# A change to a kernel

A Trainium2 kernel in Tile for eight cores. Each change is traced through the code before it is run; then its result is given, and at the end why.

## The inputs

From the reference program:

~~~python
kernel_name = 'mk_conv_preact_d2_conv_nhwc256_r2_d50e73'
~~~

The reference program's inputs, by name, type and shape, before any split over the cores:

~~~text
x: bfloat16 [32, 56, 56, 128]
L0_conv_qkv_weight: bfloat16 [384, 128]
L0_conv_qkv_bias: bfloat16 [384]
L0_conv_proj_weight: bfloat16 [128, 128]
L0_conv_proj_bias: bfloat16 [128]
L0_conv_rel_pos_table: bfloat16 [169, 8]
L1_conv_w: bfloat16 [3, 3, 128, 128]
L1_conv_pruning_mask: bfloat16 [1152, 128]
~~~

## The kernel

This version passes the check below.

~~~python
import ml_dtypes
import numpy as np
from concourse import bass, mybir
from concourse.libnrt import PhysicalAddress
from concourse.replica_groups import get_dma_mask_from_physical, logical_to_physical_core_id
BF = mybir.dt.bfloat16
F32 = mybir.dt.float32
ACTF = mybir.ActivationFunctionType
ALU = mybir.AluOpType
NI = 4
SC = 2.0 ** 20
LIM = (2.0 ** 66, 2.0 ** 14, 2.0 ** 12 * SC)
def input_shard_spec():
    return {"x": (("core_a", "core_b", "hbm"), None, None, None)}
def _consts():
    even = np.zeros((128, 2), np.float32)
    for p in range(128):
        even[p, (p // 16) % 2] = 1.0
    avg = np.zeros((128, 128), np.float32)
    for p in range(128):
        g = p // 4
        avg[p, 4 * g:4 * g + 4] = 0.25
    mask = np.zeros((128, 2, 4, 49), np.float32)
    lab = lambda i, last: (1 if i < 4 else 2) if last else 0
    for var in range(2):
        for pair in range(4):
            for w in range(2):
                wj = 2 * pair + w
                l = np.array([3 * lab(r, var == 1) + lab(c, wj == 7) for r in range(7) for c in range(7)])
                mask[64 * w:64 * w + 49, var, pair, :] = np.where(l[:, None] != l[None, :], -100.0, 0.0)
    ones = np.zeros((128, 2, 32), np.float32)
    ones[:, 0, :16] = 1.0 / SC
    ones[:, 1, 16:] = 1.0 / SC
    sel = np.zeros((85, 128), np.float32)
    for w in range(2):
        for m in range(49):
            sel[(6 - m // 7) * 13 + 6 - m % 7, 64 * w + m] = 1.0
    hm = np.zeros((128, 8), np.float32)
    for p in range(128):
        hm[p, p // 16] = 1.0
    even = np.concatenate([even, hm], 1)
    return even, avg, mask.reshape(128, -1), ones.reshape(128, -1), sel
def kernel(tc, ins, outs):
    nc = tc.nc
    out = outs[0]
    x = ins["x"]
    V, S, T, G, SP = nc.vector, nc.scalar, nc.tensor, nc.gpsimd, nc.sync
    even, avg_, mask_, ones_, sel_ = _consts()
    cb_d = nc.inline_tensor(np.concatenate([np.eye(128, dtype=np.float32), ones_, mask_], 1).astype(ml_dtypes.bfloat16), name="c_bf")
    cf_d = nc.inline_tensor(np.concatenate([avg_, even], 1).astype(np.float32), name="c_f")
    mn_d = nc.inline_tensor(np.stack([mask_.reshape(128, 2, 4, 49)[64 * w:64 * w + 49, v, p] for v in range(2) for w, p in ((0, 0), (1, 3))], 1).reshape(49, -1).astype(ml_dtypes.bfloat16), name="c_mn")
    land2 = [nc.dram_tensor(f"land2_{i}", (8, 7, 112, 512), BF) for i in range(NI)]
    sel_d = nc.inline_tensor(sel_.astype(ml_dtypes.bfloat16), name="c_sel")
    chunks = [(i, b0, b1) for i in range(2) for b0, b1 in ((0, 2), (2, 4), (4, 6), (6, 7))] + [(2, b, b + 1) for b in range(7)] + [(3, b, b + 1) for b in range(7)]
    land = [nc.dram_tensor(f"land{k}", (8, b1 - b0, 112, 512), BF) for k, (i, b0, b1) in enumerate(chunks) if i < 2 or (i == 2 and b0 < 3)]
    WORD = [7, 0, 1, 2, 3, 4, 5, 6]
    NB = 8 * NI
    from contextlib import ExitStack
    ctx = ExitStack()
    with ctx:
        cst = ctx.enter_context(tc.tile_pool(name="cst", bufs=1))
        wk = ctx.enter_context(tc.tile_pool(name="wk", bufs=2))
        sm = ctx.enter_context(tc.tile_pool(name="sm", bufs=4))
        ps_s = ctx.enter_context(tc.tile_pool(name="ps_s", bufs=1, space=bass.MemoryType.PSUM))
        ps_o = ctx.enter_context(tc.tile_pool(name="ps_o", bufs=1, space=bass.MemoryType.PSUM))
        ps_m = ctx.enter_context(tc.tile_pool(name="ps_m", bufs=2, space=bass.MemoryType.PSUM))
        sps = [ps_s.tile([128, 2, 512], F32, name=f"sp{h}") for h in range(2)]
        for t in sps:
            V.memset(t[:], 0.0)
        mm = lambda: ps_m.tile([128, 512], F32, name="mm")
        xT = [cst.tile([128, 3136], BF, name=f"xT{i}") for i in range(NI)]
        NXW = 4
        xw = [cst.tile([128, 8, 64], BF, name=f"xw{i}") for i in range(NXW)]
        x1 = xT
        xh = [cst.tile([128, 58, 60], BF, name=f"xh{i}") for i in range(2)]
        ob = [cst.tile([112, 7, 512], BF, name=f"ob{i}") for i in range(2)] * 2
        vE = [cst.tile([128, 4, 4, 32], BF, name=f"vE{i}") for i in range(3)]
        vO = [cst.tile([128, 4, 4, 32], BF, name=f"vO{i}") for i in range(3)]
        lsb = {k: cst.tile([112, 7, 512], BF, name=f"lsb{k}") for k, (i, b0, b1) in enumerate(chunks) if i == 3 or (i == 2 and b0 >= 3)}
        cb = cst.tile([128, 128 + 64 + 392], BF, name="cb")
        cf = cst.tile([128, 138], F32, name="cf")
        pT0 = cst.tile([128, 128], BF, name="pT0")
        wT = cst.tile([128, 384], BF, name="wT")
        pT = cst.tile([128, 128], BF, name="pT")
        tabr = cst.tile([85, 85, 8], BF, name="tabr")
        selb = cst.tile([85, 128], BF, name="selb")
        qkvb = cst.tile([128, 3], BF, name="qkvb")
        prb = cst.tile([128, 1], BF, name="prb")
        w_s = cst.tile([128, 9, 128], BF, name="w_s")
        m_s = cst.tile([128, 9, 128], BF, name="m_s")
        kw = cst.tile([128, 9, 128], BF, name="kw")
        epst = cst.tile([128, 1], F32, name="epst")
        tiny = cst.tile([128, 1], F32, name="tiny")
        accs = cst.tile([128, 98], F32, name="accs")
        mine = cst.tile([128, 16], F32, name="mine")
        every = cst.tile([128, 8, 16], F32, name="every")
        flag = cst.tile([1, 1], mybir.dt.int32, name="flag")
        brelN = cst.tile([49, 8, 49], BF, name="brelN")
        maskN = cst.tile([49, 4, 49], BF, name="maskN")
        onesf = cst.tile([128, 128], F32, name="onesf")
        for r0, r1 in ((0, 32), (32, 56)):
            SP.dma_start_transpose(out=xT[0][:, 56 * r0:56 * r1], in_=x[0, r0:r1].rearrange("r c h -> (r c) h"))
        S.dma_start(out=cf[:], in_=cf_d[:])
        S.dma_start(out=cb[:], in_=cb_d[:])
        S.dma_start(out=selb[:], in_=sel_d[:])
        tt = ins["L0_conv_rel_pos_table"][:, :]
        S.dma_start(out=tabr[:].rearrange("p k h -> p (k h)"), in_=bass.AP(tensor=tt.tensor, offset=tt.offset, ap=[[8, 85], [1, 680]]))
        S.preload_act_table_set("natural_log_exp_and_others")
        G.dma_start(out=qkvb[:], in_=ins["L0_conv_qkv_bias"].rearrange("(t p) -> p t", p=128))
        G.dma_start(out=prb[:], in_=ins["L0_conv_proj_bias"].rearrange("(p t) -> p t", t=1))
        SP.dma_start_transpose(out=wT[:], in_=ins["L0_conv_qkv_weight"][:, :])
        SP.dma_start_transpose(out=pT0[:], in_=ins["L0_conv_proj_weight"][:, :])
        for i in range(1, NI):
            SP.dma_start_transpose(out=xT[i][:, :], in_=x[i].rearrange("r c h -> (r c) h"))
        SP.dma_start(out=w_s[:], in_=ins["L1_conv_w"].rearrange("a b i o -> i (a b) o"))
        SP.dma_start(out=m_s[:], in_=ins["L1_conv_pruning_mask"].rearrange("(t i) o -> i t o", i=128))
        V.memset(epst[:], 1e-5)
        V.memset(tiny[:], 2.0 ** -58)
        V.memset(accs[:], 0.0)
        for t in xw:
            V.memset(t[:], 0.0)
        for t in vE + vO:
            V.memset(t[:], 0.0)
        ident = cb[:, 0:128]
        onesb = cb[:, 128:192].rearrange("p (a b) -> p a b", a=2)
        maskt = cb[:, 192:584].rearrange("p (a b c) -> p a b c", a=2, b=4)
        avg = cf[:, 0:128]
        evm = cf[:, 128:130]
        hmk = cf[:, 130:138]
        biasT = cst.tile([128, 2, 4, 4, 2, 49], BF, name="biasT")
        brel = cst.tile([128, 8, 49], BF, name="brel")
        def bias_setup():
            V.tensor_scalar(out=pT[:], in0=pT0[:], scalar1=1.0 / SC, scalar2=None, op0=ALU.mult)
            pbias = mm()
            T.matmul(pbias[:, :392].rearrange("p (h r c) -> p h r c", h=8, r=7), selb[:],
                     bass.AP(tensor=tabr[:].tensor, offset=tabr[:].offset, ap=[list(tabr[:].ap[0]), [1, 8], [104, 7], [8, 7]]), start=True, stop=True)
            S.copy(out=brel[:].rearrange("p h n -> p (h n)"), in_=pbias[:, :392])
        def bias_var(var):
            for par in range(2):
                G.tensor_tensor(out=biasT[:, var, :, :, par, :], in0=maskt[:, var].unsqueeze(1).to_broadcast([128, 4, 4, 49]),
                                in1=brel[:, par::2, :].unsqueeze(2).to_broadcast([128, 4, 4, 49]), op=ALU.add)
        def bias_exp(var):
            bv = biasT[:, var].rearrange("p a b c d -> p (a b c d)")
            S.activation(out=bv, in_=bv, func=ACTF.Exp, accum_out=accs[:, 64 + var:65 + var])
        sc9 = cst.tile([128, 128], F32, name="sc9")
        scb = cst.tile([128, 128], BF, name="scb")
        def conv_w1():
            G.memset(onesf[:], 1.0 / 1152.0)
            for t in xh:
                G.memset(t[:, 0, :], 0.0)
                G.memset(t[:, 57, :], 0.0)
                G.memset(t[:, 1:57, 0:2], 0.0)
                G.memset(t[:, 1:57, 58:60], 0.0)
            V.tensor_reduce(out=sc9[:], in_=w_s[:].rearrange("p t o -> p o t"), axis=mybir.AxisListType.X, op=ALU.add, apply_absolute_value=True)
            S.activation(out=kw[:], in_=w_s[:], func=ACTF.Sign)
        def conv_w2():
            pss = mm()
            T.matmul(pss[:, :128], onesf[:], sc9[:], start=True, stop=True)
            V.tensor_copy(out=scb[:], in_=pss[:, :128])
        def conv_w3():
            V.tensor_tensor(out=kw[:], in0=kw[:], in1=m_s[:], op=ALU.mult)
            V.tensor_tensor(out=kw[:], in0=kw[:], in1=scb[:].unsqueeze(1).to_broadcast([128, 9, 128]), op=ALU.mult)
        stt = {}
        def bn_piece(key, src, k):
            if key not in stt:
                stt[key] = sm.tile([128, 7, 6], F32, name="st" + key[0], tag="st" + key[0])
            V.bn_stats(out=stt[key][:, k, :], in_=src[:, 448 * k:448 * k + 448])
        def bn_fin(key):
            mv = sm.tile([128, 2], F32, name="mv")
            V.bn_aggr(out=mv[:], in_=stt[key][:])
            me = sm.tile([128, 2], F32, name="me")
            V.tensor_copy(out=me[:, 0:1], in_=mv[:, 0:1])
            V.scalar_tensor_tensor(out=me[:, 1:2], in0=mv[:, 0:1], scalar=mv[:, 0:1], in1=mv[:, 1:2], op0=ALU.mult, op1=ALU.add)
            return me
        def gstat(me):
            pg = mm()
            T.matmul(pg[:, 0:2], avg, me[:], start=True, stop=True)
            gm = sm.tile([128, 2], F32, name="gm")
            V.tensor_copy(out=gm[:], in_=pg[:, 0:2])
            nm2 = sm.tile([128, 1], F32, name="nm2")
            V.tensor_scalar(out=nm2[:], in0=gm[:, 0:1], scalar1=gm[:, 0:1], scalar2=-1.0, op0=ALU.mult, op1=ALU.mult)
            V.tensor_scalar(out=nm2[:], in0=nm2[:], scalar1=gm[:, 1:2], scalar2=0.0, op0=ALU.add, op1=ALU.max)
            rs = sm.tile([128, 1], F32, name="rs")
            S.activation(out=rs[:], in_=nm2[:], func=ACTF.Ln, bias=epst[:])
            S.activation(out=rs[:], in_=rs[:], func=ACTF.Exp, scale=-0.5)
            return gm, rs
        def hilo(src, name):
            t = sm.tile([128, 2], BF, name=name)
            V.tensor_copy(out=t[:, 0:1], in_=src)
            V.tensor_tensor(out=t[:, 1:2], in0=src, in1=t[:, 0:1], op=ALU.subtract)
            return t
        prm, wfs = {}, {}
        tmp = {}
        def prep_a(i):
            tmp[i] = bn_fin("a%d" % i)
        def prep_b(i):
            tmp[i] = gstat(tmp[i])
        def prep_b2(i):
            gm, rs = tmp[i]
            wf = cst.tile([128, 384], BF, name=f"wf{i % 2}", tag=f"wf{i % 2}")
            V.tensor_scalar(out=wf[:, 0:128], in0=wT[:, 0:128], scalar1=rs[:], scalar2=0.25, op0=ALU.mult, op1=ALU.mult)
            V.tensor_scalar(out=wf[:, 128:384], in0=wT[:, 128:384], scalar1=rs[:], scalar2=None, op0=ALU.mult)
            wfs[i] = wf
            tmp[i] = (wf, hilo(gm[:, 0:1], "mh"))
        def prep_c(i):
            wf, mh = tmp[i]
            pq = mm()
            T.matmul(pq[:, 0:2], wf[:, 0:128], mh[:], start=True, stop=True)
            T.matmul(pq[:, 2:4], wf[:, 256:384], mh[:], start=True, stop=True)
            pc = sm.tile([128, 4], F32, name="pc")
            V.tensor_copy(out=pc[:], in_=pq[:, 0:4])
            tmp[i] = (wf, pc)
        def prep_c2(i):
            wf, pc = tmp[i]
            qb = sm.tile([128, 1], F32, name="qb")
            V.scalar_tensor_tensor(out=qb[:], in0=qkvb[:, 0:1], scalar=0.25, in1=pc[:, 0:1], op0=ALU.mult, op1=ALU.subtract)
            V.tensor_tensor(out=qb[:], in0=qb[:], in1=pc[:, 1:2], op=ALU.subtract)
            pb = sm.tile([128, 1], F32, name="pb")
            prm[i] = (wf, qb, pb)
        def prep_c3(i):
            wf, pc = tmp[i]
            vb = sm.tile([128, 1], F32, name="vb")
            V.scalar_tensor_tensor(out=vb[:], in0=qkvb[:, 2:3], scalar=pc[:, 2:3], in1=pc[:, 3:4], op0=ALU.subtract, op1=ALU.subtract)
            tmp[i] = hilo(vb[:], "vh")
        def prep_d(i):
            pp = mm()
            T.matmul(pp[:, 0:2], pT[:], tmp[i][:], start=True, stop=True)
            pb = prm[i][2]
            V.tensor_reduce(out=pb[:], in_=pp[:, 0:2], axis=mybir.AxisListType.X, op=ALU.add)
            V.scalar_tensor_tensor(out=pb[:], in0=pb[:], scalar=SC, in1=prb[:], op0=ALU.mult, op1=ALU.add)
        qes, kts, ptd, ond, lts = {}, {}, {}, {}, {}
        def xwin(n):
            i, wi = n // 8, WORD[n % 8]
            d = xw[n % NXW][:, :, 0:49].rearrange("p w (r c) -> p w r c", r=7)
            s = xT[i][:].rearrange("p (r c) -> p r c", r=56)
            rows = [(0, 7, 7 * wi + 3)] if wi < 7 else [(0, 4, 52), (4, 7, 0)]
            for r0, r1, a in rows:
                sr = s[:, a:a + r1 - r0]
                G.tensor_copy(out=d[:, 0:7, r0:r1], in_=sr[:, :, 3:52].rearrange("p r (w c) -> p w r c", c=7))
                G.tensor_copy(out=d[:, 7, r0:r1, 0:4], in_=sr[:, :, 52:56])
                G.tensor_copy(out=d[:, 7, r0:r1, 4:7], in_=sr[:, :, 0:3])
        def stage_q(n):
            wf, qb, pb = prm[n // 8]
            pq = sps[0][:, 0, :]
            T.matmul(pq[:, :392].rearrange("p (w n) -> p w n", w=8), wf[:, 0:128], xw[n % NXW][:, :, 0:49], start=True, stop=True)
            qe = wk.tile([128, 2, 392], BF, name="qe")
            V.scalar_tensor_tensor(out=qe[:], in0=pq[:, :392].unsqueeze(1).to_broadcast([128, 2, 392]), scalar=qb[:],
                                   in1=evm.unsqueeze(2).to_broadcast([128, 2, 392]), op0=ALU.add, op1=ALU.mult)
            qes[n] = qe
        def stage_k(n):
            wf = wfs[n // 8]
            pk = sps[1][:, 0, :]
            T.matmul(pk[:, :392].rearrange("p (w n) -> p w n", w=8), wf[:, 128:256], xw[n % NXW][:, :, 0:49], start=True, stop=True)
            kt = wk.tile([128, 392], BF, name="kt")
            S.copy(out=kt[:], in_=pk[:, :392])
            kts[n] = kt
        def stage_v(n):
            wf = wfs[n // 8]
            pv = mm()
            for pr in range(4):
                T.matmul(pv[:, pr * 128:(pr + 1) * 128], xw[n % NXW][:, 2 * pr:2 * pr + 2, :].rearrange("p a s -> p (a s)"), wf[:, 256:384], start=True, stop=True)
            ve, vo = vE[n % 3], vO[n % 3]
            pvv = pv[:].rearrange("p (a q d) -> p a q d", q=2, d=16)
            cp = S.copy
            cp(out=ve[:].rearrange("p a h e -> p (a h) e")[:, :, 0:16], in_=pvv[:, :, 0, :])
            cp(out=vo[:].rearrange("p a h e -> p (a h) e")[:, :, 16:32], in_=pvv[:, :, 1, :])
        def stage_s(n):
            qe, kt = qes[n], kts[n]
            for pr in range(4):
                for hp in range(4):
                    for w in range(2):
                        wn = 2 * pr + w
                        T.matmul(sps[hp // 2][64 * w:64 * w + 49, hp % 2, pr * 98:(pr + 1) * 98].rearrange("p (a n) -> p a n", a=2), kt[32 * hp:32 * hp + 32, wn * 49:wn * 49 + 49],
                                 qe[32 * hp:32 * hp + 32, :, wn * 49:wn * 49 + 49], start=True, stop=True, skip_group_check=True)
        def stage_x(n, half):
            sp = sps[half]
            pe = wk.tile([128, 2, 4, 2, 49], BF, name="pe", bufs=3)
            S.activation(out=pe[:113].rearrange("p h a b c -> p h (a b c)"), in_=sp[:113, :, :392], func=ACTF.Exp, accum_out=accs[:113, 2 * n + half:2 * n + half + 1])
            ptd[n, half] = pe
        def mult(n, half, pr=(0, 4), eng=None):
            var = 1 if WORD[n % 8] == 7 else 0
            if pr[0] == 0:
                ptd[n, half] = ptd[n, half], wk.tile([128, 2, 4, 2, 49], BF, name="pt", bufs=5)
            pe, pt = ptd[n, half]
            f = (lambda t: t.rearrange("p h a b c -> p (h a b c)")) if pr == (0, 4) else (lambda t: t[:, :, pr[0]:pr[1]].rearrange("p h a b c -> p h (a b c)"))
            if eng is None:
                eng = V if n == NB - 1 or (half and n not in cv and (n % 2 == 0 or n > 9)) else G
            eng.tensor_tensor(out=f(pt[:113]), in0=f(pe[:113]), in1=f(biasT[:113, var, 2 * half:2 * half + 2]), op=ALU.mult)
            if pr[1] == 4:
                ptd[n, half] = pt
        def stage_o(n, od=None):
            ve, vo = vE[n % 3], vO[n % 3]
            od = ps_o.tile([128, 2, 512], F32, name="od") if od is None else od
            for par in range(2):
                for hp in range(4):
                    for w in range(2):
                        T.matmul(od[32 * hp:32 * hp + 32, w, 256:452].rearrange("p (a n) -> p a n", a=4), onesb[64 * w:64 * w + 49, par, :],
                                 ptd[n, hp // 2][64 * w:64 * w + 49, hp % 2, :, par, :], start=(par == 0), stop=(par == 1), skip_group_check=True)
            for pr in range(4):
                for par in range(2):
                    for hp in range(4):
                        for w in range(2):
                            T.matmul(od[32 * hp:32 * hp + 32, w, pr * 49:pr * 49 + 49], (ve, vo)[par][64 * w:64 * w + 49, pr, hp, :],
                                     ptd[n, hp // 2][64 * w:64 * w + 49, hp % 2, pr, par, :], start=(par == 0), stop=(par == 1), skip_group_check=True)
            lts[n] = od
        def stage_ln(n):
            od = lts[n]
            lt = wk.tile([128, 2, 196], F32, name="lt")
            S.activation(out=lt[:], in_=od[:, :, 256:452], func=ACTF.Ln, bias=tiny[:])
            lts[n] = (lt, od)
        def stage_e(n):
            if type(lts[n]) is not tuple:
                stage_ln(n)
            lt, od = lts[n]
            S.activation(out=lt[:], in_=lt[:], func=ACTF.Exp, scale=-1.0, accum_out=accs[:, 66 + n:67 + n])
        def stage_n(n):
            lt, od = lts.pop(n)
            on = wk.tile([128, 8, 49], BF, name="on")
            V.tensor_tensor(out=on[:].rearrange("p (a w) n -> p w a n", w=2), in0=od[:, :, 0:196].rearrange("p w (a n) -> p w a n", a=4),
                            in1=lt[:].rearrange("p w (a n) -> p w a n", a=4), op=ALU.mult)
            ond[n] = on
        pjs = {}
        def stage_p(n, add=True):
            pj = mm()
            pv = pj[:, :392].rearrange("p (r c) -> p r c", r=7)
            ov = ond[n][:].rearrange("p w (r c) -> p w r c", r=7)
            T.matmul(pv[:, :, 3:52].rearrange("p r (w c) -> p r w c", c=7), pT[:], ov[:, 0:7].rearrange("p w r c -> p r w c"), start=True, stop=True)
            T.matmul(pv[:, :, 52:56], pT[:], ov[:, 7, :, 0:4], start=True, stop=True)
            T.matmul(pv[:, :, 0:3], pT[:], ov[:, 7, :, 4:7], start=True, stop=True)
            pjs[n] = pj
            if add:
                x1_add(n)
        def x1_add(n):
            i, wi = n // 8, WORD[n % 8]
            pb, pj = prm[i][2], pjs.pop(n)
            for r0, r1, d in [(0, 7, 7 * wi + 3)] if wi < 7 else [(0, 4, 52), (4, 7, 0)]:
                sl = slice(56 * d, 56 * (d + r1 - r0))
                V.scalar_tensor_tensor(out=x1[i][:, sl], in0=pj[:, 56 * r0:56 * r1], scalar=pb[:], in1=xT[i][:, sl], op0=ALU.add, op1=ALU.add)
        def stage_bn(n):
            i, wi = n // 8, WORD[n % 8]
            if n % 8 == 0:
                stt["b%d" % i] = sm.tile([128, 9, 6], F32, name="stb", tag="stb")
            for k, r0, r1 in [(wi, 7 * wi + 3, 7 * wi + 10)] if wi < 7 else [(7, 52, 56), (8, 0, 3)]:
                V.bn_stats(out=stt["b%d" % i][:, k, :], in_=x1[i][:, 56 * r0:56 * r1])
        def gn2_a(i):
            tmp["g", i] = bn_fin("b%d" % i)
        def gn2_b(i):
            tmp["g", i] = gstat(tmp["g", i])
        def gn2_c(i, parts=((0, 18), (18, 56))):
            gm, rs = tmp["g", i]
            nb = sm.tile([128, 1], F32, name="nb")
            V.tensor_scalar(out=nb[:], in0=gm[:, 0:1], scalar1=rs[:], scalar2=-1.0, op0=ALU.mult, op1=ALU.mult)
            for r0, r1 in parts:
                V.tensor_scalar(out=xh[xsel[i]][:, 1 + r0:1 + r1, 2:58], in0=x1[i][:, 56 * r0:56 * r1].rearrange("p (r c) -> p r c", c=56), scalar1=rs[:], scalar2=nb[:], op0=ALU.mult, op1=ALU.add)
        ys, pcs, xsel = {}, {}, [0, 1, 0, 1]
        def conv1(i, b, t0=0, t1=9, bank=None):
            if t0 == 0:
                pcs[i, b] = mm() if bank is None else bank
            pc = pcs[i, b]
            h = xh[xsel[i]]
            for t in range(t0, t1):
                T.matmul(pc[:, :448].rearrange("p (r c) -> p r c", r=8), kw[:, t, :], h[:, 8 * b + t // 3:8 * b + t // 3 + 8, 1 + t % 3:57 + t % 3], start=(t == 0), stop=(t == 8))
        def conv_add(i, b):
            pc = pcs.pop((i, b))
            y = wk.tile([128, 448], BF, name="y")
            V.tensor_tensor(out=y[:], in0=pc[:, :448], in1=x1[i][:, 448 * b:448 * b + 448], op=ALU.add)
            ys[i, b] = y
        def conv2(i, b, spare=False):
            if spare:
                pt_ = sps[1][:112, 1, 0:256].bitcast(BF).rearrange("p (j c) -> p j c", j=4)
            else:
                pt_ = ps_m.tile([112, 4, 128], BF, name="mmt", tag="mm")[:]
            for j in range(4):
                T.transpose(out=pt_[:, j, :], in_=ys[i, b][:, j:j + 445:4], identity=ident)
            (V.tensor_copy if spare else S.copy)(out=ob[i][:, b, :], in_=pt_.rearrange("p j c -> p (j c)"))
        cbox = []
        def send(k):
            i, b0, b1 = chunks[k] if k < len(chunks) else (k - len(chunks) - 1, 0, 7)
            land_k = None if k in lsb else land[k] if k < len(chunks) else land2[i]
            src = ob[i][:, b0:b1, :]
            ov = lambda img: out[img, 8 * b0:8 * b1].rearrange("r c f -> (r c f)").rearrange("(b p f) -> p b f", p=112, f=512)
            for arm in tc.SwitchCoreId([mybir.EngineType.Pool, mybir.EngineType.SP], n=128):
                rank = arm.logical % 8
                base = arm.logical - rank
                dphys = logical_to_physical_core_id(base)
                dphys = getattr(dphys, "phys", dphys)
                if rank == 0:
                    cbox[0].wait_entry_barrier(synchronizes=[lsb[k][:] if k in lsb else land_k[:]])
                    SP.dma_start(out=ov(i), in_=src)
                    inc = 0
                    for r in range(1, 8):
                        sp_ = logical_to_physical_core_id(base + r)
                        sp_ = getattr(sp_, "phys", sp_)
                        inc += bin(get_dma_mask_from_physical(sp_, dphys)).count("1")
                    cbox[0].wait_inc(cbox[0].sems[k], inc, acquire=[lsb[k][:] if k in lsb else land_k[:]])
                    dst = out[:, 8 * b0:8 * b1].rearrange("(k i) r c f -> i k (r c f)", i=NI)[i, 1:8]
                    if k not in lsb:
                        SP.dma_start(out=dst, in_=land_k[1:8].rearrange("k b p f -> k (b p f)"))
                    else:
                        SP.dma_start(out=dst.rearrange("k (p f) -> p k f", f=512), in_=lsb[k][:])
                else:
                    pa = PhysicalAddress.from_phys(dphys, node_id=arm.node_id_4)
                    cbox[0].remote_dma(land_k[rank].rearrange("b p f -> p b f") if k not in lsb else lsb[k][:, rank - 1, :], src if k not in lsb else ob[i][:, b0, :], remote_sem=cbox[0].sems[k], pid=pa.pnc, routing_id=pa.rid,
                                  dma_engine_mask=get_dma_mask_from_physical(int(arm) % 128, dphys))
        ck = {(i, b1): k for k, (i, b0, b1) in enumerate(chunks)}
        def flag_send():
            okt = sm.tile([128, 98], F32, name="okt")
            for a, b, lim in ((0, 64, LIM[0]), (64, 66, LIM[1]), (66, 98, LIM[2])):
                V.tensor_scalar(out=okt[:, a:b], in0=accs[:, a:b], scalar1=lim, scalar2=None, op0=ALU.is_le)
            okm = sm.tile([128, 1], F32, name="okm")
            V.tensor_reduce(out=okm[:], in_=okt[:], axis=mybir.AxisListType.X, op=ALU.min)
            V.tensor_copy(out=mine[:], in_=okm[:].to_broadcast([128, 16]))
            cc = cbox[0]
            cc.remote_dma_broadcast_einops(every[:], mine[:], remote_sem=cc.sems[len(chunks)], repeat="R p f -> S p R f")
            cc.wait_inc(cc.sems[len(chunks)], 16, acquire=[every[:]])
        def flag_min():
            tmp["f"] = sm.tile([128, 1], F32, name="okm")
            V.tensor_reduce(out=tmp["f"][:], in_=every[:], axis=mybir.AxisListType.XY, op=ALU.min)
        def flag_mm():
            okm, pf = tmp["f"], mm()
            T.matmul(pf[0:1, 0:1], okm[:], onesf[:, 0:1], start=True, stop=True)
            tmp["f"] = pf
        def flag_out():
            V.tensor_scalar(out=flag[:], in0=tmp["f"][0:1, 0:1], scalar1=-1152.0, scalar2=128.0, op0=ALU.mult, op1=ALU.add)
        def slow_image(i):
            xtok = lsb[max(lsb)][:].rearrange("p a f -> p (a f)").rearrange("p (t c) -> p t c", c=128)
            SP.dma_start(out=xtok, in_=x[i].rearrange("r c h -> (r c) h").rearrange("(t p) h -> p t h", p=112))
            for t4 in range(7):
                pt_ = ps_m.tile([128, 4, 128], BF, name="mmx", tag="mm")
                for j in range(4):
                    T.transpose(out=pt_[:, j, 0:112], in_=xtok[:, 4 * t4 + j, :], identity=ident[:112, :112])
                V.tensor_copy(out=xT[i][:, 448 * t4:448 * t4 + 448].rearrange("p (j t) -> p j t", j=4), in_=pt_[:, :, 0:112])
            stt.pop("a%d" % i)
            stt.pop("b%d" % i)
            for k in range(7):
                bn_piece("a%d" % i, xT[i], k)
            for f in (prep_a, prep_b, prep_b2, prep_c, prep_c2, prep_c3, prep_d):
                f(i)
            wf, qb, pb = prm[i]
            qm = xh[1][:].rearrange("p r c -> p (r c)")[:, 0:3136].rearrange("p (h n) -> p h n", h=8)
            vm = w_s[:49, 0:8, :]
            wa = w_s[:49]
            vd = bass.AP(tensor=wa.tensor, offset=wa.offset, ap=[list(wa.ap[0]), [144, 8], [1, 16]])
            for n in range(8 * i, 8 * i + 8):
                wi = WORD[n % 8]
                xwin(n)
                pq = sps[0][:, 0, :]
                T.matmul(pq[:, :392].rearrange("p (w n) -> p w n", w=8), wf[:, 0:128], xw[n % NXW][:, :, 0:49], start=True, stop=True)
                for h in range(8):
                    V.tensor_scalar(out=qm[:, h, :], in0=pq[:, :392], scalar1=qb[:], scalar2=hmk[:, h:h + 1], op0=ALU.add, op1=ALU.mult)
                stage_k(n)
                kt = kts[n]
                on = wk.tile([128, 8, 49], BF, name="on")
                for w in range(8):
                    sp = sps[0][:49, 1, 0:392].rearrange("p (h m) -> p h m", h=8)
                    for h in range(8):
                        T.matmul(sp[:, h], qm[:, h, 49 * w:49 * w + 49], kt[:, 49 * w:49 * w + 49], start=True, stop=True)
                    sf_ = wk.tile([128, 2, 196], F32, name="lt")
                    sf = sf_[:49].rearrange("p a b -> p (a b)").rearrange("p (h m) -> p h m", h=8)
                    V.tensor_tensor(out=sf, in0=sp, in1=brelN[:], op=ALU.add)
                    V.tensor_tensor(out=sf, in0=sf, in1=maskN[:, 2 * (wi == 7) + (w == 7), :].unsqueeze(1).to_broadcast([49, 8, 49]), op=ALU.add)
                    mx = sm.tile([49, 8], F32, name="mx")
                    V.tensor_reduce(out=mx[:], in_=sf, axis=mybir.AxisListType.X, op=ALU.max)
                    V.tensor_tensor(out=sf, in0=sf, in1=mx[:].unsqueeze(2).to_broadcast([49, 8, 49]), op=ALU.subtract)
                    S.activation(out=sf, in_=sf, func=ACTF.Exp)
                    dn = sm.tile([49, 8], F32, name="dn")
                    V.tensor_reduce(out=dn[:], in_=sf, axis=mybir.AxisListType.X, op=ALU.add)
                    V.reciprocal(out=dn[:], in_=dn[:])
                    V.tensor_scalar(out=dn[:], in0=dn[:], scalar1=SC, scalar2=None, op0=ALU.mult)
                    p_ = wk.tile([128, 2, 4, 2, 49], BF, name="pe", bufs=3)
                    p = p_[:49, 0].rearrange("p a b c -> p (a b) c")
                    V.tensor_tensor(out=p, in0=sf, in1=dn[:].unsqueeze(2).to_broadcast([49, 8, 49]), op=ALU.mult)
                    px = ps_m.tile([128, 4, 128], BF, name="mmx", tag="mm")
                    pxv = px[:49].rearrange("p a b -> p (a b)")[:, 0:400].rearrange("p (h n) -> p h n", h=8)[:, :, 0:49]
                    for h in range(8):
                        T.transpose(out=pxv[:, h], in_=p[:, h], identity=ident[:49, :49])
                    q_ = wk.tile([128, 2, 4, 2, 49], BF, name="pt", bufs=5)
                    pq_ = q_[:49, 0].rearrange("p a b c -> p (a b) c")
                    V.tensor_copy(out=pq_, in_=pxv)
                    pv = sps[1][:49, 0, 0:128]
                    T.matmul(pv, xw[n % NXW][:, w, 0:49], wf[:, 256:384], start=True, stop=True)
                    V.tensor_copy(out=vd, in_=pv.rearrange("p (h d) -> p h d", h=8))
                    po = sps[1][:, 1, 0:49]
                    for h in range(8):
                        T.matmul(po, vm[:, h, :], pq_[:, h], start=(h == 0), stop=(h == 7))
                    V.tensor_copy(out=on[:, w, :], in_=po)
                ond[n] = on
                stage_p(n)
            for k in range(7):
                bn_piece("b%d" % i, x1[i], k)
            gn2_a(i)
            gn2_b(i)
            gn2_c(i)
            for b in range(7):
                conv1(i, b)
                conv_add(i, b)
                conv2(i, b)
            send(len(chunks) + 1 + i)
        def slow():
            for i in range(NI):
                xsel[i] = 0
            SP.dma_start(out=maskN[:].rearrange("p a b -> p (a b)"), in_=mn_d[:])
            px = ps_m.tile([128, 4, 128], BF, name="mmx", tag="mm")
            pxv = px[:49].rearrange("p a b -> p (a b)")[:, 0:400].rearrange("p (h n) -> p h n", h=8)[:, :, 0:49]
            for h in range(8):
                T.transpose(out=pxv[:, h], in_=brel[:49, h, :], identity=ident[:49, :49])
            V.tensor_copy(out=brelN[:], in_=pxv)
            V.memset(w_s[:], 0.0)
            for i in range(NI):
                slow_image(i)
        early, late = {}, {}
        first = {1: [0, 0, 1, 1, 2, 3, 4], 2: list(range(6, 13)), 3: list(range(13, 20))}
        for i in range(1, NI):
            b = 8 * (i - 1)
            for k in range(7):
                late.setdefault(first[i][k], []).append(lambda i=i, k=k: bn_piece("a%d" % i, xT[i][:], k))
            late.setdefault(b + 4, []).append(lambda i=i: prep_a(i))
            early.setdefault(b + 5, []).append(lambda i=i: prep_b(i))
            late.setdefault(b + 5, []).append(lambda i=i: prep_b2(i))
            early.setdefault(b + 6, []).append(lambda i=i: prep_c(i))
            late.setdefault(b + 6, []).extend([lambda i=i: prep_c2(i), lambda i=i: prep_c3(i)])
            early.setdefault(b + 7, []).append(lambda i=i: prep_d(i))
        late.setdefault(5, []).append(conv_w1)
        late.setdefault(6, []).append(conv_w2)
        late.setdefault(7, []).append(conv_w3)
        cv = {8 * i + 10 + b: (i, b) for i in range(NI - 1) for b in range(7)}
        for n in (31, 32):
            cv.pop(n)
        E = mybir.EngineType
        with tc.manual_schedule(engines={E.PE, E.Activation, E.DVE, E.Pool}):
            for k in range(7):
                bn_piece("a0", xT[0], k)
            prep_a(0)
            xwin(0)
            bias_setup()
            bias_var(1)
            bias_var(0)
            xwin(1)
            prep_b(0)
            prep_b2(0)
            bias_exp(1)
            stage_k(0)
            prep_c(0)
            prep_c2(0)
            stage_q(0)
            stage_v(0)
            prep_c3(0)
            prep_d(0)
        late.setdefault(0, []).append(lambda: bias_exp(0))
        pend = []
        tq = []
        E = mybir.EngineType
        def flush(spare=False):
            if tq:
                c = tq.pop(0)
                conv2(*c, spare)
                if (c[0], c[1] + 1) in ck:
                    pend.append(ck[c[0], c[1] + 1])
        def bn(n):
            stage_bn(n)
            if n % 8 == 7:
                gn2_a(n // 8)
        with tc.manual_schedule(engines={E.PE, E.Activation, E.DVE, E.Pool}):
            for n in range(NB - 1):
                if n == 2:
                    cbox.append(ctx.enter_context(tc.collective(replica_groups=[list(range(8))], shared_outs=[l[:] for l in land] + [l[:] for l in lsb.values()] + [l[:] for l in land2] + [every[:]], sems=len(chunks) + 1 + NI)))
                if n + 2 < NB:
                    xwin(n + 2)
                stage_s(n)
                if n % 8 == 1 and n > 8:
                    stage_p(n - 2)
                    stage_bn(n - 2)
                    stage_x(n, 0)
                    mult(n, 0)
                    stage_x(n, 1)
                    stage_o(n - 1)
                    mult(n, 1)
                    while pend:
                        send(pend.pop(0))
                    gn2_a(n // 8 - 1)
                    stage_q(n + 1)
                    stage_ln(n - 1)
                    stage_k(n + 1)
                    stage_e(n - 1)
                    gn2_b(n // 8 - 1)
                    stage_n(n - 1)
                    flush()
                    stage_v(n + 1)
                    gn2_c(n // 8 - 1)
                    for f in late.get(n, []):
                        f()
                    continue
                stage_x(n, 0)
                mult(n, 0)
                stage_x(n, 1)
                if n >= 1:
                    stage_o(n - 1)
                if n >= 2:
                    stage_p(n - 2)
                mult(n, 1, (0, 3) if n in cv else (0, 4))
                while pend:
                    send(pend.pop(0))
                if n >= 2 and n in cv and n % 8 != 1:
                    bn(n - 2)
                for f in early.get(n, []):
                    f()
                if n in cv:
                    conv1(*cv[n], 0, 4)
                if n + 1 < NB:
                    stage_q(n + 1)
                    if n in cv:
                        mult(n, 1, (3, 4), V)
                    if n >= 1:
                        stage_ln(n - 1)
                    stage_k(n + 1)
                if n >= 1:
                    stage_e(n - 1)
                if n in cv and n + 1 < NB:
                    stage_v(n + 1)
                if n in cv:
                    conv1(*cv[n], 4, 6)
                    flush(True)
                    conv1(*cv[n], 6, 9)
                if n not in cv:
                    flush(True)
                if n >= 1:
                    stage_n(n - 1)
                if n >= 2 and n not in cv and n % 8 != 1:
                    bn(n - 2)
                if n in cv:
                    conv_add(*cv[n])
                if n + 1 < NB and n not in cv:
                    stage_v(n + 1)
                flush(True)
                if n in cv:
                    tq.append(cv[n])
                for f in late.get(n, []):
                    f()
            n = NB - 1
            stage_s(n)
            stage_x(n, 0)
            mult(n, 0)
            stage_x(n, 1)
            stage_o(n - 1)
            stage_e(n - 1)
            stage_p(n - 2, False)
            conv2(*tq.pop(0))
            pend.append(ck[2, 5])
            conv1(2, 5, 0, 6, bank=sps[0][:, 0, :])
            mult(n, 1)
            x1_add(n - 2)
            bn(n - 2)
            while pend:
                send(pend.pop(0))
            stage_o(n, sps[1])
            stage_n(n - 1)
            stage_e(n)
            stage_p(n - 1)
            conv1(2, 5, 6, 9)
            od = ps_o.tile([128, 2, 512], F32, name="od")
            stage_n(n)
            bn(n - 1)
            stage_p(n)
            bn(n)
            conv1(2, 6, 0, 6, bank=od[:, 0, :])
            conv_add(2, 5)
            gn2_b(NI - 1)
            conv1(2, 6, 6, 9)
            conv2(2, 5)
            send(ck[2, 6])
            gn2_c(NI - 1, ((0, 9), (9, 25), (25, 56)))
            conv_add(2, 6)
            tq.append((2, 6))
            banks = [sps[1][:, 0, :], sps[0][:, 0, :], od[:, 0, :]]
            for b in range(7):
                if b == 1:
                    flag_send()
                conv1(NI - 1, b, bank=banks[b % 3])
                flush()
                if b == 4:
                    flag_mm()
                conv_add(NI - 1, b)
                if b == 3:
                    flag_min()
                if b == 4:
                    flag_out()
                tq.append((NI - 1, b))
                while pend:
                    send(pend.pop(0))
            flush()
            send(pend.pop(0))
        bad = nc.values_load(flag[0:1, 0:1], min_val=0, max_val=128)
        with tc.If(bad > 0):
            slow()
~~~

## The check

Each version is built for the chip and then run in the instruction-level simulator with its race detector on. The run must end, and the outputs must be finite and agree with the reference within bounds. A version can fail by a data race, a semaphore race, a deadlock, NaN or inf, wrong values, a read of memory that it has not written, or a refusal by the build. The simulator fills memory that was never written with NaN and refuses most reads of bytes that still belong to an earlier tile. Tile gives a tile its slot at its first write; tiles of one tag take their slots in the order in which the code first writes them, while other ready work may be reordered; a deadlock over slots is found when the kernel is built.

## Change 1, to the kernel above

~~~diff
--- before.py
+++ after.py
@@ -91,7 +91,7 @@
         kw = cst.tile([128, 9, 128], BF, name="kw")
         epst = cst.tile([128, 1], F32, name="epst")
         tiny = cst.tile([128, 1], F32, name="tiny")
-        accs = cst.tile([128, 98], F32, name="accs")
+        accs = cst.tile([128, 99], F32, name="accs")
         mine = cst.tile([128, 16], F32, name="mine")
         every = cst.tile([128, 8, 16], F32, name="every")
         flag = cst.tile([1, 1], mybir.dt.int32, name="flag")
@@ -139,9 +139,11 @@
             for par in range(2):
                 G.tensor_tensor(out=biasT[:, var, :, :, par, :], in0=maskt[:, var].unsqueeze(1).to_broadcast([128, 4, 4, 49]),
                                 in1=brel[:, par::2, :].unsqueeze(2).to_broadcast([128, 4, 4, 49]), op=ALU.add)
-        def bias_exp(var):
-            bv = biasT[:, var].rearrange("p a b c d -> p (a b c d)")
-            S.activation(out=bv, in_=bv, func=ACTF.Exp, accum_out=accs[:, 64 + var:65 + var])
+        def bias_exp(var, half=None):
+            bv = biasT[:, var] if half is None else biasT[:, var, 2 * half:2 * half + 2]
+            bv = bv.rearrange("p a b c d -> p (a b c d)")
+            k = 98 if half else 64 + var
+            S.activation(out=bv, in_=bv, func=ACTF.Exp, accum_out=accs[:, k:k + 1])
         sc9 = cst.tile([128, 128], F32, name="sc9")
         scb = cst.tile([128, 128], BF, name="scb")
         def conv_w1():
@@ -284,7 +286,7 @@
             pe, pt = ptd[n, half]
             f = (lambda t: t.rearrange("p h a b c -> p (h a b c)")) if pr == (0, 4) else (lambda t: t[:, :, pr[0]:pr[1]].rearrange("p h a b c -> p h (a b c)"))
             if eng is None:
-                eng = V if n == NB - 1 or (half and n not in cv and (n % 2 == 0 or n > 9)) else G
+                eng = V if n == NB - 1 or (half and n not in cv) else G
             eng.tensor_tensor(out=f(pt[:113]), in0=f(pe[:113]), in1=f(biasT[:113, var, 2 * half:2 * half + 2]), op=ALU.mult)
             if pr[1] == 4:
                 ptd[n, half] = pt
@@ -404,8 +406,8 @@
                                   dma_engine_mask=get_dma_mask_from_physical(int(arm) % 128, dphys))
         ck = {(i, b1): k for k, (i, b0, b1) in enumerate(chunks)}
         def flag_send():
-            okt = sm.tile([128, 98], F32, name="okt")
-            for a, b, lim in ((0, 64, LIM[0]), (64, 66, LIM[1]), (66, 98, LIM[2])):
+            okt = sm.tile([128, 99], F32, name="okt")
+            for a, b, lim in ((0, 64, LIM[0]), (64, 66, LIM[1]), (66, 98, LIM[2]), (98, 99, LIM[1])):
                 V.tensor_scalar(out=okt[:, a:b], in0=accs[:, a:b], scalar1=lim, scalar2=None, op0=ALU.is_le)
             okm = sm.tile([128, 1], F32, name="okm")
             V.tensor_reduce(out=okm[:], in_=okt[:], axis=mybir.AxisListType.X, op=ALU.min)
@@ -544,9 +546,6 @@
             prep_c2(0)
             stage_q(0)
             stage_v(0)
-            prep_c3(0)
-            prep_d(0)
-        late.setdefault(0, []).append(lambda: bias_exp(0))
         pend = []
         tq = []
         E = mybir.EngineType
@@ -593,6 +592,33 @@
                 stage_x(n, 0)
                 mult(n, 0)
                 stage_x(n, 1)
+                if n not in cv:
+                    if n >= 1:
+                        stage_o(n - 1)
+                    if n == 0:
+                        prep_c3(0)
+                        prep_d(0)
+                        bias_exp(0, 0)
+                    stage_q(n + 1)
+                    mult(n, 1)
+                    if n >= 1:
+                        stage_ln(n - 1)
+                    stage_k(n + 1)
+                    if n == 1:
+                        bias_exp(0, 1)
+                    if n >= 2:
+                        stage_p(n - 2)
+                    for f in early.get(n, []):
+                        f()
+                    if n >= 1:
+                        stage_e(n - 1)
+                        stage_n(n - 1)
+                    if n >= 2:
+                        bn(n - 2)
+                    stage_v(n + 1)
+                    for f in late.get(n, []):
+                        f()
+                    continue
                 if n >= 1:
                     stage_o(n - 1)
                 if n >= 2:
~~~

### Trace

1. The diff, hunk by hunk.
 - `accs` grows from 98 to 99 fp32 columns.
 - `bias_exp` takes `half`. It touches either all of `biasT[:, var]` or the two head pairs `2*half:2*half+2`. Its sum goes to column 98 for half 1, otherwise to 64+var.
 - `mult` picks its engine by `half and n not in cv`, without the parity term.
 - `flag_send` makes `okt` 99 wide and adds the range (98, 99).
 - The prologue loses `prep_c3(0)`, `prep_d(0)` and the late entry `bias_exp(0)`.
 - The loop gains a branch `if n not in cv: ... continue`. It reorders `stage_o`, `stage_q`, `mult(n, 1)`, `stage_ln`, `stage_k`, `stage_p`, `stage_e`, `stage_n`, `bn`, `stage_v` and the early and late lists. It touches `sps`, `od`, tag `mm`, `biasT` and `accs`.

2. Which trips enter the branch? `cv` holds 10..16, 18..24 and 26..30, since 31 and 32 are popped. The loop runs n = 0..30, so 0..9, 17 and 25 are not in `cv`. Trips 9, 17 and 25 leave earlier through `n % 8 == 1 and n > 8`. The branch therefore serves n = 0..8.

3. Does the branch lose a `flush`, a `send` or a conv? `tq` is first appended at n = 10 under `if n in cv`, and in the loop `pend` is filled only by `flush`. Both are empty through n = 8, and `conv1` is not due there. Nothing is lost. The `cbox` append at n == 2 stands above the branch and still runs.

4. Columns of `accs`. `V.memset(accs[:], 0.0)` covers all 99. For half 0, `98 if half else 64 + var` gives 64; for half 1 it gives 98; for `None` with var 1 it gives 65. `okt` ranges 0:64, 64:66, 66:98 and 98:99 tile the 99 columns, so `tensor_reduce` reads only written bytes. `66 + n` ends at 97, so column 98 is not shared.

5. The moved prep. `prep_c3(0)` reads `tmp[0]`, still `(wf, pc)` because `prep_c2` does not replace it. It then leaves the hi/lo tile for `prep_d(0)`, which writes `prm[0][2]`. The first reader of that `pb` is `x1_add(0)`, called from `stage_p(0)` at n = 2. Between these, `tmp[1]` is a different key and `pT` was written in `bias_setup`. The writer at n = 0 precedes the reader.

6. PSUM in the new order. At n = 0, `stage_q(1)` writes `sps[0][:, 0, :392]`, whose scores were read by `stage_x(0, 0)`, issued earlier. `stage_k(1)` writes `sps[1][:, 0]` after `stage_x(0, 1)`. The next `stage_s` overwrites these banks after `qe` and `kt` were copied out. Tile tracks each of these hazards. Tag `mm` has two slots: in a trip such as n = 5 the allocations are `stage_p` pj, `prep_b` pg and `stage_v` pv. Each is read by a Vector or Scalar instruction placed after its writer and before the next slot request that needs it. `od` has one slot: `stage_o(n - 1)` is followed by `stage_ln` and `stage_n(n - 1)` in the same trip, so the slot is free before the next trip's `stage_o`.

7. Data carried over. `stage_p(n - 2)` reads `ond[n - 2]`, set by `stage_n(n - 2)` in the previous trip: at n = 2, `ond[0]` from n = 1. At the last trip, n = 8, `stage_q(9)`, `stage_k(9)` and `stage_v(9)` are issued, and trip 9 begins with `stage_s(9)` and `stage_p(7)`, whose `on` came from n = 8. `vE[n % 3]` for n + 1 differs from that of n and n - 1. The hand-over holds.

8. The engine for `mult`. For n = 1, 3, 5, 7 half 1 now goes to V. Operands are SBUF bf16 and all start at partition 0, so the rule about inputs in different quadrants is not met. Legal.

9. Now the bias. When is `biasT[:, 0]` turned from raw bias into its exponential, compared with its readers? The prologue does `bias_var(1)`, `bias_var(0)` and `bias_exp(1)`, so variant 0 leaves the prologue raw. `WORD[0] = 7`, so n = 0 uses variant 1, already exponentiated. `WORD[1] = 0`, so n = 1 is the first reader of variant 0.
 - Half 0: `bias_exp(0, 0)` is issued in trip 0, and `mult(1, 0)` in trip 1 comes after it. Correct.
 - Half 1: trip 1 issues, in order, `stage_o(0)`, `stage_q(2)`, `mult(1, 1)`, `stage_ln(0)`, `stage_k(2)`, and only then `bias_exp(0, 1)`.
 
 `mult(1, 1)` reads `biasT[:113, 0, 2:4]` while it is still the output of `bias_var(0)`. Tile derives a write-after-read edge from this order, which makes the Exp wait for the multiply. So there is no race, and on every schedule the multiply sees the raw bias. In the earlier code `late[0]` placed the whole Exp before trip 1.

10. What does a raw bias do? `pt` becomes exp(s) times (mask + relative bias) for head pairs 2 and 3 of n = 1. The mask for variant 0 is non-zero at `wj == 7`, that is pair 3, w = 1, partitions 64..112, where keys whose column label differs hold -100. For a query column below 4, three of seven key columns differ: 21 keys. For the other queries it is 28.

11. `stage_o(1)` at n = 2 forms the denominator in `od[64:128, 1, 256 + 147:452]`: the sum over keys of exp(s)·raw / SC. Those 21 or 28 terms of about -100·exp(s) dominate unless the table entries are themselves near 100 or the attention is extremely peaked on unmasked keys with positive bias. The sum is negative, and `tiny` = 2^-58 cannot lift it: one term of -100/2^20 is about -1e-4. The other windows of those heads sum raw table values of either sign, so negative sums may also occur there.

12. `stage_ln(1)` at n = 2 is `S.activation(... func=ACTF.Ln, bias=tiny[:])` on that negative value. The logarithm of a negative number is NaN; the Trainium skill does not state the Ln table's result for negatives. `stage_e(1)` takes Exp of it into `lt` and sums it into `accs[:, 67]`, `stage_n(1)` multiplies it into `on`, and `stage_p(1)` spreads it through `pT` to all channels of `x1[0]`.

13. Does the fallback hide this? A NaN in `accs` compared with `is_le` would presumably give 0, so `flag` would become positive and `slow()` would recompute the images from `brel`, which is untouched. That could repair the final `out`, but it comes long after the NaN in `lt`, `on`, `x1[0]` and the first output stores. The fault on the way is already there.

14. Weighing. Slots, PSUM order, flag columns and moved prep all close. The one fault is `mult(1, 1)` standing before `bias_exp(0, 1)`, and it is certain on every schedule. It first shows as the Ln of a negative denominator at n = 2. Forecast: the version fails with NaN on the way. Finite wrong values are the lesser possibility, should the Ln yield a finite number for negatives; a rescue by the slow path is less likely still.

Verdict before the run: it produces NaN or inf (chance of passing: 4 in 100).

### Result

The version produced NaN or inf.

~~~text
concourse.bass_interp.WorkerFailure: Worker process crashed during simulation: 1 (exit code 1), 2 (exit code 1), 3 (exit code 1), 4 (exit code 1), 5 (exit code 1), 6 (exit code 1), 7 (exit code 1), 8 (exit code 1)
Worker 1 raised bass_rust.NonfiniteError: dt.float32@od_531_set+256:[[1024, 128], [512, 2], [1, 196]]_acted has 13168 nan elements, 26.243622448979593%
(The other workers' errors are in this exception's `raised`, and on stderr.)
~~~

## Trying a fix

Step 9 found it: `bias_exp(0, 1)` follows `mult(1, 1)`. The message names `od` columns from 256, [128, 2, 196], as `stage_ln` reads them: 13168 of 50176 elements, 26.24%, within the 25088 on partitions 64 to 127 that head pairs 2 and 3 fill.

~~~diff
--- before.py
+++ after.py
@@ -601,10 +601,10 @@
                         bias_exp(0, 0)
                     stage_q(n + 1)
+                    if n == 1:
+                        bias_exp(0, 1)
                     mult(n, 1)
                     if n >= 1:
                         stage_ln(n - 1)
                     stage_k(n + 1)
-                    if n == 1:
-                        bias_exp(0, 1)
                     if n >= 2:
                         stage_p(n - 2)
~~~

The Exp of half 1 now precedes its first reader, so `mult(1, 1)` waits for it and the denominators become positive sums. The Scalar queue meets it after `stage_x(1, 1)`, and it waits only for the earlier Pool add, so no cycle arises. No tile, slot or column is added. The halves still use columns 64 and 98. A fault in the reordered trips hidden by the NaN remains possible, but their slots and readers close on a recount. Chance of passing: 93 in 100.

The patched version passed the check.

The run confirms that issuing `bias_exp(0, 1)` before `mult(1, 1)` removes the NaN; the patched version was not run on a chip. The patch cures the fault and keeps the split Exp. It changes one order: the half-1 Exp now stands on the Scalar queue ahead of `stage_ln(0)` and the copy in `stage_k(2)`. The end of trip 0 is another possible place. That the NaNs lie on partitions 64 to 127 follows from the code; the message prints only their count.

## Why change 1 failed

The rule comes from the code: `mult(1, 1)` must read `biasT[:, 0, 2:4]` after its Exp, and Tile keeps the order in which the code issues the two. In the passing kernel `late[0]` protected these lines, since it ran the whole Exp before trip 1.

On a chip the multiply would take the raw bias in the same order; whether the final output is then wrong depends on the chip's Ln result and on the rescue by `slow()`, which neither the code nor the message shows.

The trace in hindsight. The forecast was right, and by the real cause: step 9 decided it, with steps 11 and 12 carrying it to the Ln.

Step 8 is incomplete: "For n = 1, 3, 5, 7 half 1 now goes to V". Trip 9 moves too, since 9 is not in `cv` and the old test `n > 9` kept it on G; the list is 1, 3, 5, 7, 9.

Step 11 treated the masked window as the main source. Each head fills 16 equal rows, so that window can give at most 4·49 = 196 sums, or 3136 elements. At least 10032 NaNs come from other windows, which the step left at "may also occur".

Step 12 rests on the Ln of a negative; the simulator gives NaN. Step 13 guessed the `is_le` result for NaN; that was not run.

To carry over. When an in-place Exp on a table is split and moved into a software-pipelined loop, check for each part that it is issued before the first instruction that needs its result; Tile orders a late one after that reader and raises no race.
